# Softmax denominators: some exponential tiles summed by accumulating DMAs into the spare rows of htn, with new tile lists, semaphores and GpSimd order

A Trainium2 kernel in raw Bass, reviewed for correctness before it was run.

## The reference

~~~python
import numpy as np
import jax
import jax.numpy as jnp
def _softmax(x, axis=-1):
    return jax.nn.softmax(x, axis=axis)
def _gelu(x):
    return jax.nn.gelu(x, approximate=True)
def _silu(x):
    return jax.nn.silu(x)
def _sigmoid(x):
    return jax.nn.sigmoid(x)
def _layernorm(x, axis=-1, eps=1e-05):
    m = jnp.mean(x, axis=axis, keepdims=True)
    v = jnp.var(x, axis=axis, keepdims=True)
    return (x - m) / jnp.sqrt(v + eps)
def _scatter_add(tgt, idx, src, axis=0):
    return tgt.at[idx].add(src)
def _segment_sum(src, seg, n):
    return jax.ops.segment_sum(src, seg, n)
kernel_name = 'mk_adj_preln_d1_adj_r2_1c3452'
def setup_inputs(seed: int=0):
    np.random.seed(seed)
    _w = jnp.asarray
    def _rec_inputs():
        import jax
        import jax.numpy as jnp
        _gk = jax.random.key(seed)
        x = -0.0005207 + 1.001 * jax.random.normal(jax.random.fold_in(_gk, 1), (2048, 256), jnp.float32)
        _a = jax.random.bernoulli(jax.random.fold_in(_gk, 2), 0.00195312, (2048, 2048))
        _a = jnp.logical_or(_a, jnp.swapaxes(_a, -1, -2))
        _a = jnp.logical_or(_a, jnp.eye(2048, dtype=bool))
        adj = _a.astype(jnp.int32)
        _nm = jnp.ones((2048,), dtype=bool)
        nodemask = jnp.where(_nm, 1.0, 0.0).astype(jnp.int32)
        return (x, adj, nodemask)
    x, adj, nodemask = _rec_inputs()
    def _L0_gnn_setup():
        import jax, jax.numpy as jnp
        import numpy as np
        D = 256
        H = 8
        HD = D // H
        EPS = 1e-05
        NEG = -1e+30
        def layer_norm(x, scale, bias):
            mu = jnp.mean(x, axis=-1, keepdims=True)
            var = jnp.mean(jnp.square(x - mu), axis=-1, keepdims=True)
            return (x - mu) * jax.lax.rsqrt(var + EPS) * scale + bias
        key = jax.random.key(seed)
        ks = jax.random.split(key, 16)
        S = T = 2048
        inp = {'h_source': jax.random.normal(ks[0], (S, D), jnp.float32), 'h_target': jax.random.normal(ks[1], (T, D), jnp.float32), 'edge_mask': jax.random.randint(ks[2], (T, S), 0, 2, jnp.int32), 'source_mask': jnp.ones((S,), jnp.int32), 'target_mask': jnp.ones((T,), jnp.int32), 'ln1_scale': jnp.ones((D,), jnp.float32), 'ln1_bias': jnp.zeros((D,), jnp.float32), 'Wq': jax.random.normal(ks[3], (D, D), jnp.float32) / np.sqrt(D), 'bq': jnp.zeros((D,), jnp.float32), 'Wk': jax.random.normal(ks[4], (D, D), jnp.float32) / np.sqrt(D), 'bk': jnp.zeros((D,), jnp.float32), 'Wv': jax.random.normal(ks[5], (D, D), jnp.float32) / np.sqrt(D), 'bv': jnp.zeros((D,), jnp.float32), 'Wo': jax.random.normal(ks[6], (D, D), jnp.float32) / np.sqrt(D), 'bo': jnp.zeros((D,), jnp.float32), 'ln2_scale': jnp.ones((D,), jnp.float32), 'ln2_bias': jnp.zeros((D,), jnp.float32), 'W1': jax.random.normal(ks[7], (D, 4 * D), jnp.float32) / np.sqrt(D), 'W2': jax.random.normal(ks[8], (4 * D, D), jnp.float32) / np.sqrt(4 * D)}
        return inp
    _L0_gnn_all = _L0_gnn_setup()
    _L0_gnn_in = {k: v for k, v in _L0_gnn_all.items() if k in ('h_target', 'ln1_scale', 'ln1_bias', 'Wq', 'bq', 'Wk', 'bk', 'Wv', 'bv', 'Wo', 'bo', 'ln2_scale', 'ln2_bias', 'W1', 'W2')}
    del _L0_gnn_all
    return {'x': x, 'adj': adj, 'nodemask': nodemask, 'L0_gnn_h_target': _L0_gnn_in['h_target'], 'L0_gnn_ln1_scale': _L0_gnn_in['ln1_scale'], 'L0_gnn_ln1_bias': _L0_gnn_in['ln1_bias'], 'L0_gnn_Wq': _L0_gnn_in['Wq'], 'L0_gnn_bq': _L0_gnn_in['bq'], 'L0_gnn_Wk': _L0_gnn_in['Wk'], 'L0_gnn_bk': _L0_gnn_in['bk'], 'L0_gnn_Wv': _L0_gnn_in['Wv'], 'L0_gnn_bv': _L0_gnn_in['bv'], 'L0_gnn_Wo': _L0_gnn_in['Wo'], 'L0_gnn_bo': _L0_gnn_in['bo'], 'L0_gnn_ln2_scale': _L0_gnn_in['ln2_scale'], 'L0_gnn_ln2_bias': _L0_gnn_in['ln2_bias'], 'L0_gnn_W1': _L0_gnn_in['W1'], 'L0_gnn_W2': _L0_gnn_in['W2']}
def reference(x, adj, nodemask, L0_gnn_h_target, L0_gnn_ln1_scale, L0_gnn_ln1_bias, L0_gnn_Wq, L0_gnn_bq, L0_gnn_Wk, L0_gnn_bk, L0_gnn_Wv, L0_gnn_bv, L0_gnn_Wo, L0_gnn_bo, L0_gnn_ln2_scale, L0_gnn_ln2_bias, L0_gnn_W1, L0_gnn_W2):
    import jax
    import jax.numpy as jnp
    def _L0_gnn_ref(h_source, h_target, edge_mask, source_mask, target_mask, ln1_scale, ln1_bias, Wq, bq, Wk, bk, Wv, bv, Wo, bo, ln2_scale, ln2_bias, W1, W2):
        import jax, jax.numpy as jnp
        import numpy as np
        D = 256
        H = 8
        HD = D // H
        EPS = 1e-05
        NEG = -1e+30
        def layer_norm(x, scale, bias):
            mu = jnp.mean(x, axis=-1, keepdims=True)
            var = jnp.mean(jnp.square(x - mu), axis=-1, keepdims=True)
            return (x - mu) * jax.lax.rsqrt(var + EPS) * scale + bias
        smask = (source_mask == 1)[:, None]
        tmask = (target_mask == 1)[:, None]
        hs = layer_norm(h_source, ln1_scale, ln1_bias)
        ht = layer_norm(h_target, ln1_scale, ln1_bias)
        hs = jnp.where(smask, hs, 0.0)
        ht = jnp.where(tmask, ht, 0.0)
        T, S = (ht.shape[0], hs.shape[0])
        q = (ht @ Wq + bq).reshape(T, H, HD) / jnp.sqrt(jnp.float32(HD))
        k = (hs @ Wk + bk).reshape(S, H, HD)
        v = (hs @ Wv + bv).reshape(S, H, HD)
        logits = jnp.einsum('thd,shd->hts', q, k)
        logits = jnp.where(edge_mask[None] != 0, logits, NEG)
        probs = jax.nn.softmax(logits, axis=-1)
        ctx = jnp.einsum('hts,shd->thd', probs, v).reshape(T, D)
        attn = ctx @ Wo + bo
        attn = jnp.where(tmask, attn, 0.0)
        ht = ht + attn
        ht = layer_norm(ht, ln2_scale, ln2_bias)
        ht = jnp.where(tmask, ht, 0.0)
        ff = jax.nn.gelu(ht @ W1) @ W2
        return ht + ff
    h = jnp.maximum(_layernorm(x, axis=-1), 0.0)
    x = x + _L0_gnn_ref(h, L0_gnn_h_target, adj, nodemask, nodemask, L0_gnn_ln1_scale, L0_gnn_ln1_bias, L0_gnn_Wq, L0_gnn_bq, L0_gnn_Wk, L0_gnn_bk, L0_gnn_Wv, L0_gnn_bv, L0_gnn_Wo, L0_gnn_bo, L0_gnn_ln2_scale, L0_gnn_ln2_bias, L0_gnn_W1, L0_gnn_W2)
    return x
_drawn_inputs = setup_inputs
def setup_inputs(seed=0):
    import zlib
    import numpy as np
    out = dict(_drawn_inputs(seed))
    spreads = {'L0_gnn_ln1_scale': (1.0, 0.2),
     'L0_gnn_ln1_bias': (0.0, 0.1),
     'L0_gnn_bq': (0.0, 0.411),
     'L0_gnn_bk': (0.0, 0.8),
     'L0_gnn_bv': (0.0, 0.1),
     'L0_gnn_bo': (0.0, 0.1),
     'L0_gnn_ln2_scale': (1.0, 0.2),
     'L0_gnn_ln2_bias': (0.0, 0.1)}
    factors = {}
    for name, (base, spread) in spreads.items():
        noise = np.random.default_rng([zlib.crc32(name.encode()), seed]).standard_normal(out[name].shape)
        drawn = base * np.exp(spread * noise) if base else spread * noise
        out[name] = jnp.asarray(drawn.astype(out[name].dtype))
    for name, factor in factors.items():
        out[name] = (out[name] * factor).astype(out[name].dtype)
    return out
~~~

## The kernel before

This version passed the check below.

Parts that the change does not touch are left out, as marked.

~~~python
from contextlib import ExitStack
import concourse.bass as bass
from concourse import mybir
F32 = mybir.dt.float32
F32R = mybir.dt.float32r
BF16 = mybir.dt.bfloat16
I32 = mybir.dt.int32
U16 = mybir.dt.uint16
ACT = mybir.ActivationFunctionType
ALU = mybir.AluOpType
AX_X = mybir.AxisListType.X
P = 128
HEADS = 8
HD = 32
EPS = 1e-5
MASKED = -(2.0 ** 100)
HALF_EDGE = 8128.0
FLOOR = 1e-30
LIMIT = 2.0e17
CHUNK = 512
TILES = CHUNK // P
RING = 12
SLOTS = 3
RSQRT_GUESS = 0x5F3759DF
NEWTON = 3
WARM = 2
HALF = 2
def graph_attention(nc, x, adj, nodemask, h_target, ln1_scale, ln1_bias, Wq, bq, Wk, bk, Wv, bv, Wo, bo,
                    ln2_scale, ln2_bias, W1, W2, out):
    S, D = x.shape
    FF = W1.shape[1]
    NCH = S // CHUNK
    ST = S // P
    DC = D // P
    FC = FF // P
    GROUPS = D // P
    PER = P // HD
    PAIRS = PER // 2
    GT = GROUPS * ST
    NT = NCH * GT
    QSCALE = float(HD) ** -0.5
    LAST = NCH - 1
    ADDED = [0, 1, 2, 4, 7, 9, 11, 13]
    TAKEN = [i for i in range(ST) if i not in ADDED]
    OPS = (len(ADDED) - 1) * PAIRS
    QUARTERS = [2, 2, 3, 2] * (ST // 4)
    FIRST = 3
    QUARTER = CHUNK // 4
    assert sum(QUARTERS) == 4 * (len(TAKEN) + 1)
    def place(k):
        return k // GT, k % GT // ST, k % ST
    def added_through(k, pair):
        c, g, i = place(k)
        return (c * GROUPS + g) * OPS + max(ADDED.index(i) - 1, 0) * PAIRS + pair + 1
    x_rows = x.rearrange("(n p) d -> p n d", p=P)
    ht_rows = h_target.rearrange("(n p) d -> p n d", p=P)
    out_rows = out.rearrange("(n p) d -> p n d", p=P)
    adj_rows = adj.rearrange("(n p) s -> n p s", p=P)
    sums_saved = nc.dram_tensor("sums_saved", [HEADS, S], F32).ap()
    inverse_saved = nc.dram_tensor("inverse_saved", [HEADS, S], F32).ap()
    k_hi_saved = nc.dram_tensor("k_hi_saved", [P, GROUPS, S], F32).ap()
    k_lo_saved = nc.dram_tensor("k_lo_saved", [P, GROUPS, S], F32).ap()
    q_hi_saved = nc.dram_tensor("q_hi_saved", [P, GROUPS, S], F32).ap()
    q_lo_saved = nc.dram_tensor("q_lo_saved", [P, GROUPS, S], F32).ap()
    v_saved = nc.dram_tensor("v_saved", [P, ST, D], F32).ap()
    ht_saved = nc.dram_tensor("ht_saved", [P, ST, D], F32).ap()
    PACK = CHUNK * HEADS // P
    with ExitStack() as ctx:
        def sb(name, shape, dt, scope=ctx):
            return scope.enter_context(nc.sbuf_tensor(name, shape, dt))
        def sem(name):
            return ctx.enter_context(nc.semaphore(name))
        slot = [ctx.enter_context(nc.psum_tensor(f"slot{i}", [P, 2, CHUNK], F32)) for i in range(SLOTS)]
        acc = ctx.enter_context(nc.psum_tensor("acc", [P, 2, CHUNK], F32))
        slot4 = [s[:].rearrange("p a (b c) -> p (a b) c", c=D) for s in slot]
        acc4 = acc[:].rearrange("p a (b c) -> p (a b) c", c=D)
        VECTORS = (ln1_scale, ln1_bias, bk, bq, ln2_scale, ln2_bias, bv)
        NV = DC * len(VECTORS) + ST
# ... lines 79 to 82 left out
        gamma1, beta1, kbias, qbias_raw, gamma2_col, beta2_col, bv_col = (
            columns[:, DC * n:DC * n + DC] for n in range(len(VECTORS)))
        nodes = sb("nodes", [P, ST], F32)
        qbias = sb("qbias", [P, GROUPS], F32)
# ... lines 87 to 107 left out
        inverse = sb("inverse", [P, GROUPS, CHUNK], F32)
        htn = sb("htn", [P, ST, D], F32)
        with ExitStack() as late:
            w1_lo = sb("w1_lo", [P, DC, FF], F32R, late)
# ... lines 112 to 123 left out
        V = sb("V", [P, ST, D], F32, att)
        with ExitStack() as late:
            w1_hi = sb("w1_hi", [P, DC, FF], F32R, late)
            w2_hi = sb("w2_hi", [P, FC, D], F32R, late)
        q_hi, q_lo = [None, None], [None, None]
        q_hi[0] = sb("q_hi0", [P, GROUPS, CHUNK], F32R, att)
        q_lo[0] = sb("q_lo0", [P, GROUPS, CHUNK], F32R, att)
# ... lines 131 to 163 left out
        with ExitStack() as late:
            yT_hi = sb("yT_hi", [P, DC, CHUNK], F32R, late)
            yT_lo = sb("yT_lo", [P, DC, CHUNK], F32R, late)
            yT = [sb(f"yT{i}", [P, DC, CHUNK], F32, late) for i in range(2)]
        probs = sb("probs", [P, RING, 2, CHUNK], F32, att)
        added_up = sb("added_up", [P, PAIRS, 2, CHUNK], F32, att)
        sums_wide = sb("sums_wide", [P, CHUNK], F32, att)
        raw = maskT[:, (LAST - 1) % 2].rearrange("p i t -> p (i t)").bitcast(F32)
# ... lines 172 to 212 left out
        q_lo_out = sem("q_lo_out")
        ht_kept = sem("ht_kept")
        ht_again = sem("ht_again")
        q_kept = sem("q_kept")
        q_again = sem("q_again")
        kept = sem("kept")
        wo_in = sem("wo_in")
        rows_in = sem("rows_in")
        bv_spread = sem("bv_spread")
        rest_projected = sem("rest_projected")
        rest_made = sem("rest_made")
        adj_in = [sem("adj_in_even"), sem("adj_in_odd")]
        mask_turned = [sem("mask_turned_even"), sem("mask_turned_odd")]
        scored = sem("scored")
        masked = sem("masked")
        exped = sem("exped")
        added = sem("added")
        context_done = sem("context_done")
        closed = sem("closed")
        context_out = sem("context_out")
        sums_out = sem("sums_out")
        sums_stored = sem("sums_stored")
        sums_in = sem("sums_in")
        inverted = sem("inverted")
        largest_made = sem("largest_made")
        inverses_stored = sem("inverses_stored")
        inverses_in = sem("inverses_in")
        divided = sem("divided")
        last_divided = sem("last_divided")
        residual = sem("residual")
        w1_in = sem("w1_in")
        w2_in = sem("w2_in")
        w1_hi_made = sem("w1_hi_made")
# ... lines 246 to 286 left out
        slow_gelu = sem("slow_gelu")
        slow_narrowed = sem("slow_narrowed")
        slow_summed = sem("slow_summed")
        slow_stored = sem("slow_stored")
        gate = {n: sem(f"gate_{n}") for n in ("sp", "pool", "act", "dve", "pe")}
        block = ctx.enter_context(nc.Block())
        def rows_of(c):
            return slice(c * TILES, (c + 1) * TILES)
        def half_of(h):
            return slice(h * TILES // HALF, (h + 1) * TILES // HALF)
        def cols_of(c):
            return slice(c * CHUNK, (c + 1) * CHUNK)
        def queries_made(c):
            return (q_hi[c], q_lo[c]) if c < 2 else (q_hi_staged[c - 2], q_lo_staged[c - 2])
        SPARE = slice(2 * TILES, 4 * TILES)
        added_spare = htn[:, SPARE, :].rearrange("p t d -> p (t d)").rearrange(
            "p (a b n) -> p a b n", a=PAIRS, b=2)
        def added_at(G):
            return added_up if G % 2 else added_spare
        def packed(saved, c):
            return saved[:, cols_of(c)].rearrange("h (a b) -> h a b", b=PACK)
        def row_vector(v):
            return v.rearrange("(o d) -> o d", o=1).to_broadcast([P, D])
        def load_flag(engine, name):
            engine.wait_ge(flag_made, 2)
            engine.sem_inc(gate[name], 1)
            return engine.value_load(flag[0:1, 0:1], min_val=0, max_val=1)
        ATTENDED = {0: (1, slot4[1]), 2: (2, slot4[0]), 1: (3, acc4), 3: (4, slot4[2])}
        SECOND_A = 2 * TILES + 2
        SECOND = SECOND_A + 6
        HALF_A = 2 * TILES // HALF + 2
        HALF_STEPS = HALF_A + 6
        def source_steps(c):
            return SECOND * (c - 1) + HALF * HALF_STEPS if c else 0
        TARGET_A = 2 * TILES + 1
        TARGET = TARGET_A + 5
        LN2 = 2 * TILES + 3 + 3 * NEWTON + TILES
        SLOW_MIX = 8 + 3 * NEWTON + 5
        SPLITS = 4
        SPLIT_EVERY = 5
        SPLIT_FROM = PAIRS * (NT - ST) - 12
        UG = PAIRS * ST
        UC = PAIRS * GT
        @block.sync
        def _(sp):
            def turn_mask(c, t):
                n = c * TILES + t
                sp.wait_ge(adj_in[n % 2], 16 * (n // 2 + 1))
                if c == 1 and t == 0:
                    sp.wait_ge(rest_made, 2)
                if c >= 2 and t == 0:
                    sp.wait_ge(masked, UC * (c - 1))
                if n:
# ... lines 340 to 342 left out
            def store_sums(c, g):
                G = c * GROUPS + g
# ... lines 345 to 350 left out
            def spread_inverse(c):
# ... lines 352 to 356 left out
                for g in range(GROUPS):
                    heads = inverse_saved[g * PER:(g + 1) * PER, cols_of(c)]
                    sp.dma_start(inverse[:, g, :], heads[:, None, :].to_broadcast([PER, HD, CHUNK])
                                 ).then_inc(inverses_in, 16)
            def keep_queries(c):
# ... lines 362 to 375 left out
            sp.dma_start(xs[:, rows_of(3), :], x_rows[:, rows_of(3), :]).then_inc(x_in[3], 16)
            sp.dma_start(htn[:, rows_of(0), :], ht_rows[:, rows_of(0), :]).then_inc(ht_in[0], 16)
            sp.dma_start(wq[:], Wq.rearrange("(c p) n -> p c n", p=P)).then_inc(wq_in, 16)
            sp.dma_start(wo[:], Wo.rearrange("(c p) n -> p c n", p=P)).then_inc(wo_in, 16)
# ... lines 380 to 382 left out
            for c in range(1, NCH):
                sp.dma_start(htn[:, rows_of(c), :], ht_rows[:, rows_of(c), :]).then_inc(ht_in[c], 16)
            turn_mask(0, 1)
            turn_mask(0, 2)
            turn_mask(0, 3)
            sp.wait_ge(normed_t, ST)
            sp.dma_start(ht_saved, htn[:]).then_inc(ht_kept, 16)
            turn_mask(1, 0)
            turn_mask(1, 1)
# ... lines 392 to 396 left out
            for c in range(NCH):
# ... lines 398 to 412 left out
                if c == LAST:
                    sp.wait_ge(ht_kept, 16)
                    sp.dma_start(htn[:, SPARE, :], ht_saved[:, SPARE, :]).then_inc(ht_again, 16)
                if c < LAST:
                    turn_mask(c + 1, 2)
# ... lines 418 to 421 left out
            pack_sums(LAST)
            sp.wait_ge(closed, NCH * GROUPS)
            sp.wait_ge(kept, 16 * 3)
            sp.dma_start(xr[:], x_rows[:, rows_of(0), :]).then_inc(x_again, 16)
# ... lines 426 to 429 left out
            for c in range(LAST):
# ... lines 431 to 435 left out
                if c == LAST - 1:
                    sp.wait_ge(ht_kept, 16)
                    sp.wait_ge(q_kept, 32 * NCH)
                    general = load_flag(sp, "sp")
# ... lines 440 to 444 left out
            with sp.If(general):
# ... lines 446 to 468 left out
                sp.wait_ge(slow_stored, 16 * (ST + 1))
        @block.gpsimd
        def _(pool):
            def load_adj(c, t):
                n = c * TILES + t
                if n >= 2:
                    pool.wait_ge(mask_turned[n % 2], 16 * (n // 2))
                pool.dma_start(adj_raw[:, n % 2, :], adj_rows[n]).then_inc(adj_in[n % 2], 16)
            nc.gpsimd.memset(ident[:], 0.0).then_inc(made, 1)
            nc.gpsimd.memset(ones[:], 1.0).then_inc(made, 1)
            pool.wait_ge(made, 2)
            nc.gpsimd.affine_select(out=ident[:], in_=ident[:], compare_op=ALU.not_equal, fill=1.0, base=0,
                                    pattern=[[-1, P]], channel_multiplier=1).then_inc(made, 1)
            pool.dma_start(vec_rows[NV - ST:NV, :], nodemask.rearrange("(n p) -> n p", p=P)).then_inc(nodes_in, 16)
            pool.dma_start(node_row[:], nodemask.rearrange("(o s) -> o s", o=1).to_broadcast([P, S])
                           ).then_inc(node_row_in, 16)
            pool.wait_ge(x_in[2], 16)
            load_adj(0, 0)
            pool.wait_ge(x_in[3], 16)
            load_adj(0, 1)
            load_adj(0, 2)
            load_adj(0, 3)
            load_adj(1, 0)
            load_adj(1, 1)
            def add_up(c, g, i, pair):
                k = (c * GROUPS + g) * ST + i
                def at(tile):
                    return probs[:, ((k - i + tile) * PAIRS + pair) % RING]
                G = c * GROUPS + g
                total = added_at(G)[:, pair]
                pool.wait_ge(exped, k * PAIRS + pair + 1)
                if i == ADDED[1]:
                    if G == 0:
                        pool.wait_ge(ht_kept, 16)
                    elif G >= 2:
                        pool.wait_ge(closed, G - 1)
                    nc.gpsimd.tensor_tensor(total, at(ADDED[0]), at(i), ALU.add).then_inc(added, 1)
                else:
                    pool.wait_ge(added, added_through(k, pair) - PAIRS)
                    nc.gpsimd.tensor_tensor(total, total, at(i), ALU.add).then_inc(added, 1)
            def divide(c, g):
                pool.wait_ge(inverses_in, 16 * GROUPS * (c + 1))
                pool.wait_ge(context_out, GROUPS * c + g + 1)
                cc = context[:, g, cols_of(c)]
                nc.gpsimd.tensor_tensor(cc, cc, inverse[:, g, :], ALU.mult).then_inc(divided, 1)
            wide = [P, TILES, D]
            def make_residual(c, step):
                h = htn[:, rows_of(c), :]
                if step == 0:
                    if c == 0:
                        pool.wait_ge(rest_made, 2)
                        pool.wait_ge(ht_kept, 16)
                    elif c == 2:
                        pool.wait_ge(ht_again, 16)
                    nc.gpsimd.tensor_tensor(h, h, gamma1_row[:, None, :].to_broadcast(wide), ALU.mult
                                            ).then_inc(residual, 1)
                else:
                    pool.wait_ge(residual, 2 * c + 1)
                    nc.gpsimd.tensor_tensor(h, h, rest_row[:, None, :].to_broadcast(wide), ALU.add
                                            ).then_inc(residual, 1)
            for c in range(NCH):
                for g in range(GROUPS):
                    for i in ADDED[1:]:
                        for pair in range(PAIRS):
                            add_up(c, g, i, pair)
                        n = c + 1 + g
                        if i in (ADDED[4], ADDED[6]) and n < NCH and (c or g):
                            load_adj(n, 2 - 2 * g + (i == ADDED[6]))
                        elif i in (ADDED[4], ADDED[6]) and c == 0 and g == 0:
                            load_adj(1, 2 + (i == ADDED[6]))
                        if c == LAST and g == 1 and i == ADDED[3]:
                            pool.wait_ge(w1_hi_made, SPLITS)
                            nc.gpsimd.tensor_tensor(w1_lo[:], w1_raw, w1_hi[:].bitcast(F32), ALU.subtract
                                                    ).then_inc(w1_lo_made, 1)
                    if c and c < LAST:
                        divide(c - 1, g)
                    elif c == LAST and g == 0:
                        divide(c - 1, 0)
                        divide(c - 1, 1)
                    if c == 0:
                        make_residual(0, g)
                    elif c == 1 and g == 0:
                        make_residual(1, 0)
                    elif c == 2 and g == 1:
                        make_residual(1, 1)
            make_residual(2, 0)
            make_residual(2, 1)
            pool.wait_ge(y_lo_out, DC)
            make_residual(LAST, 0)
            make_residual(LAST, 1)
            general = load_flag(pool, "pool")
            with pool.If(general):
                pool.wait_ge(slow_loaded, 16 * 7)
                with pool.Fori(0, ST) as j:
                    pool.wait_ge(slow_masked, j * (PAIRS * HEADS) + 1)
                    pool.sem_inc(gate["pool"], 1)
                    pool.dma_start(slow_adj[:].rearrange("p a s -> p (a s)"),
                                   adj_rows[bass.ds(j, 1)].rearrange("o p s -> (o p) s")).then_inc(slow_adj_in, 16)
        @block.scalar
        def _(act):
# ... lines 569 to 603 left out
            def normalise_target(c):
                act.wait_ge(norm_t, TARGET * (c + 1))
                for t in range(c * TILES, (c + 1) * TILES):
                    nc.scalar.activation(htn[:, t, :], htn[:, t, :], ACT.Identity, bias=shift_t[:, t, :],
                                         scale=rstd_t[:, t, :]).then_inc(normed_t, 1)
            def keys_hi(c, groups=range(GROUPS)):
# ... lines 610 to 616 left out
            def target_affine(c):
                act.wait_ge(t_turned, c + 1)
                if c < 2:
                    act.wait_ge(v_projected, c + 3)
                else:
                    act.wait_ge(q_projected, GROUPS * (c - 1))
                for d in range(DC):
                    nc.scalar.activation(hsT[c % 2][:, d, :], (acc if c == 0 else slot[0])[:, d, :], ACT.Identity,
                                         bias=beta1[:, d:d + 1], scale=gamma1[:, d:d + 1]).then_inc(t_affine, 1)
            def queries_hi(c):
                for g in range(GROUPS):
                    act.wait_ge(q_projected, GROUPS * c + g + 1)
                    nc.scalar.activation(queries_made(c)[0][:, g, :], (acc if c == 0 else slot[1 + c % 2])[:, g, :],
                                         ACT.Identity, bias=qbias[:, g:g + 1]).then_inc(q_hi_out, 1)
            def mask_beta(c):
# ... lines 632 to 681 left out
            target_affine(1)
            normalise_target(2)
            target_root(3)
            target_affine(2)
            normalise_target(3)
            act.wait_ge(q_scaled, 2)
            queries_hi(0)
            target_affine(3)
            queries_hi(1)
            queries_hi(2)
            queries_hi(3)
            def exponentials(u):
                act.wait_ge(masked, u + 1)
                p = probs[:, u % RING]
                nc.scalar.activation(p, p, ACT.Exp).then_inc(exped, 1)
            def evacuate_context(G):
                c, g = G // GROUPS, G % GROUPS
                act.wait_ge(context_done, G + 1)
                if G == 0:
                    act.wait_ge(q_kept, 32 * NCH)
                nc.scalar.copy(context[:, g, cols_of(c)], acc[:, 0, :]).then_inc(context_out, 1)
            def evacuate_sums(G):
                act.wait_ge(closed, G + 1)
                if G:
                    act.wait_ge(sums_stored, 16 * G)
                nc.scalar.activation(sums_wide[:], acc[:, 1, :], ACT.Copy, bias=FLOOR).then_inc(sums_out, 1)
            def split_weights(step):
                if step == 0:
                    act.wait_ge(w1_in, 16)
                    act.wait_ge(scored, GT * LAST)
                    act.wait_ge(q_kept, 32 * NCH)
                elif step == SPLITS:
                    act.wait_ge(w2_in, 16)
                if step < SPLITS:
                    d, fs = step // 2, slice(step % 2 * FF // 2, (step % 2 + 1) * FF // 2)
                    nc.scalar.copy(w1_hi[:, d, fs], w1_raw[:, d, fs]).then_inc(w1_hi_made, 1)
                elif step < 2 * SPLITS:
                    fs = slice((step - SPLITS) * FC // SPLITS, (step - SPLITS + 1) * FC // SPLITS)
                    nc.scalar.copy(w2_hi[:, fs, :], w2_raw[:, fs, :]).then_inc(w2_hi_made, 1)
            for u in range(PAIRS * NT):
                exponentials(u)
                if u % UG == 1 and u > 1:
                    evacuate_context(u // UG - 1)
                if u % UG == 7 and u > 7:
                    evacuate_sums(u // UG - 1)
                if u >= SPLIT_FROM and (u - SPLIT_FROM) % SPLIT_EVERY == 0:
                    split_weights((u - SPLIT_FROM) // SPLIT_EVERY)
            evacuate_context(NCH * GROUPS - 1)
            nc.scalar.activation(warm[:], columns[:, 0:1], ACT.Gelu_apprx_tanh).then_inc(warmed, 1)
            evacuate_sums(NCH * GROUPS - 1)
            def y_affine(c):
                act.wait_ge(y_turned, c + 1)
                if c == 0:
                    act.wait_ge(w1_lo_made, 1)
                    act.wait_ge(kept, 16 * 3)
                if c >= 2:
                    act.wait_ge(joined, DC * (c - 1))
# ... lines 739 to 785 left out
        def _(dve):
# ... lines 787 to 805 left out
            def centre_rows(ts, done, tiles):
                row_stats(xs, ts.start, moments, ts.start, norm_x, done, tiles)
                nc.vector.tensor_scalar(shift[:, ts, :], moments[:, ts, 0:1], -1.0, None, ALU.mult
                                        ).then_inc(centred, 1)
            def centre_half(h):
# ... lines 811 to 852 left out
            def test_nodes():
                dve.wait_ge(node_row_in, 16)
                nc.vector.tensor_scalar(node_row[:], node_row[:], 1.0, None, ALU.is_equal).then_inc(row_tested, 1)
            def source_affine(c):
                dve.wait_ge(x_turned, c + 1)
# ... lines 858 to 870 left out
            def queries_lo(c):
                hi, lo = queries_made(c)
                for g in range(GROUPS):
                    dve.wait_ge(q_hi_out, GROUPS * c + g + 1)
                    nc.vector.scalar_tensor_tensor(out=lo[:, g, :], in0=(acc if c == 0 else slot[1 + c % 2])[:, g, :],
                                                   scalar=qbias[:, g:g + 1], in1=hi[:, g, :].bitcast(F32),
                                                   op0=ALU.add, op1=ALU.subtract).then_inc(q_lo_out, 1)
# ... lines 878 to 889 left out
            dve.wait_ge(columns_made, 1)
            nc.vector.tensor_scalar(nodes[:], columns[:, NV - ST:NV], 1.0, None, ALU.is_equal).then_inc(nodes_made, 1)
            dve.wait_ge(nodes_made, 1)
            half_scale(0)
# ... lines 894 to 923 left out
            queries_lo(1)
            queries_lo(2)
            queries_lo(3)
            def invert(c):
                dve.wait_ge(sums_in, 16 * (c + 1))
                nc.vector.reciprocal(inverses[:, c, :], sums[:, c, :]).then_inc(inverted, 1)
            def mask(u):
                k = u // PAIRS
                c, g, i = place(k)
                if u % UC == 0:
                    for n in range((c + 1) * TILES - 2, (c + 1) * TILES):
                        dve.wait_ge(mask_turned[n % 2], 16 * (n // 2 + 1))
                dve.wait_ge(scored, k + 1)
                if u >= RING:
                    previous = (u - RING) // PAIRS
                    if place(previous)[2] in ADDED:
                        dve.wait_ge(added, added_through(previous, u % PAIRS))
                m = maskT[:, c % 2, i:i + 1, :].bitcast(U16).to_broadcast([P, 2, CHUNK])
                nc.vector.scalar_tensor_tensor(out=probs[:, u % RING], in0=m, scalar=-HALF_EDGE,
                                               in1=slot[u % SLOTS][:], op0=ALU.add, op1=ALU.min).then_inc(masked, 1)
            for u in range(PAIRS * NT):
                mask(u)
                if u >= UC and u % UC == 14:
                    invert(u // UC - 1)
            def add_residual(c):
                n, src = ATTENDED[c]
                dve.wait_ge(attended, n)
                dve.wait_ge(residual, 2 * c + 2)
                y = htn[:, rows_of(c), :]
                nc.vector.tensor_tensor(y, src, y, ALU.add).then_inc(mixed, 1)
            va, ne, rs = spread[:, 0:TILES, :], newton[:], rstd[:, 0:TILES, :]
            def y_stats(c):
                dve.wait_ge(mixed, ATTENDED[c][0])
                row_stats(htn, c * TILES, second, 0, norm_y, c * LN2)
            def y_root(c):
                done = c * LN2 + 2 * TILES
                nc.vector.tensor_scalar(va, second[:, :, 1:2], EPS, None, ALU.add).then_inc(norm_y, 1)
                dve.wait_ge(norm_y, done + 1)
                nc.vector.tensor_scalar(rs.bitcast(I32), va.bitcast(I32), 1, None, ALU.arith_shift_right
                                        ).then_inc(norm_y, 1)
                dve.wait_ge(norm_y, done + 2)
# ... lines 965 to 976 left out
            def y_apply(c):
                for t in range(TILES):
                    y = htn[:, c * TILES + t, :]
                    nc.vector.tensor_scalar(y, y, second[:, t, 0:1], rs[:, t, :], ALU.subtract, ALU.mult
                                            ).then_inc(norm_y, 1)
# ... lines 982 to 1039 left out
            def find_largest():
# ... lines 1041 to 1044 left out
                dve.wait_ge(largest_made, 2)
                nc.vector.tensor_reduce(largest_all[:], largest[:], AX_X, ALU.max).then_inc(largest_made, 1)
            def make_flag():
                dve.wait_ge(largest_turned, 1)
                nc.vector.tensor_reduce(largest_one[:], slot[2][0:1, 0, 0:P], AX_X, ALU.max).then_inc(flag_made, 1)
                dve.wait_ge(flag_made, 1)
                nc.vector.tensor_scalar(flag[:], largest_one[:], LIMIT, None, ALU.is_gt).then_inc(flag_made, 1)
            add_residual(0)
            y_stats(0)
# ... lines 1054 to 1089 left out
            with dve.If(general):
# ... lines 1091 to 1093 left out
                with dve.Fori(0, ST) as j:
# ... lines 1095 to 1100 left out
                    for h in range(HEADS):
# ... lines 1102 to 1104 left out
                        for b in range(2):
                            nc.vector.scalar_tensor_tensor(out=logits[:, b], in0=slow_adj[:, b], scalar=MASKED,
                                                           in1=slot[b][:].rearrange("p a t -> p (a t)"),
                                                           op0=ALU.mult, op1=ALU.add).then_inc(slow_masked, 1)
                        dve.wait_ge(slow_masked, j * (PAIRS * HEADS) + 2 * h + 3)
                        nc.vector.tensor_reduce(slow_max[:, 0:1], row, AX_X, ALU.max).then_inc(slow_maxed, 1)
                        dve.wait_ge(slow_maxed, j * (2 * HEADS) + 2 * h + 1)
                        nc.vector.tensor_scalar(slow_max[:, 1:2], slow_max[:, 0:1], -1.0, None, ALU.mult
# ... lines 1113 to 1135 left out
                    dve.wait_ge(slow_mixed, base + 5)
                    nc.vector.tensor_scalar(sv, second[:, 0, 1:2], EPS, None, ALU.add).then_inc(slow_mixed, 1)
                    dve.wait_ge(slow_mixed, base + 6)
                    nc.vector.tensor_scalar(sr.bitcast(I32), sv.bitcast(I32), 1, None, ALU.arith_shift_right
# ... lines 1140 to 1159 left out
                    dve.wait_ge(slow_mixed, base + 11 + 3 * NEWTON)
                    nc.vector.tensor_scalar(y, y, nodes[:, bass.ds(j, 1)], None, ALU.mult).then_inc(slow_mixed, 1)
                    dve.wait_ge(slow_mixed, base + 12 + 3 * NEWTON)
                    dve.wait_ge(slow_stored, j * 16 + 16)
# ... lines 1164 to 1169 left out
        def _(pe):
# ... lines 1171 to 1231 left out
            pe.wait_ge(made, 3)
            pe.wait_ge(vectors_in, 16 * len(VECTORS))
            pe.wait_ge(nodes_in, 16)
            pe.transpose(acc[:, 0, 0:NV], vec_rows[:], ident[0:NV, 0:NV]).then_inc(columns_turned, 1)
            def warm_up(products):
                for n in range(products):
                    pe.matmul(acc[:, 1, :], ident[:], ident[:, None, :].to_broadcast([P, TILES, P]), start=True, stop=True)
            warm_up(WARM)
            turn_source(0)
# ... lines 1241 to 1265 left out
            def scores(k):
                c, g, i = place(k)
                if k == 0:
                    pe.wait_ge(t_affine, DC * NCH)
                    pe.wait_ge(q_lo_out, GROUPS * LAST)
                    pe.wait_ge(k_lo_out, GROUPS * NCH)
                elif k == 1:
                    pe.wait_ge(q_lo_out, GROUPS * NCH)
                    pe.wait_ge(masked, 1)
                else:
                    pe.wait_ge(masked, PAIRS * k - 1)
                if c >= 2 and k % GT == 0:
                    pe.wait_ge(q_again, 32 * (c - 1))
                hi, lo = q_hi[c % 2], q_lo[c % 2]
                for n, (keys_part, queries_part) in enumerate(((k_hi, hi), (k_lo, hi), (k_hi, lo))):
                    for j in range(PER):
                        head = slice(HD * j, HD * j + HD)
                        mm = pe.matmul(slot[(PAIRS * k + j // 2) % SLOTS][:, j % 2, :],
                                       keys_part[head, g, i * P:(i + 1) * P], queries_part[head, g, :],
                                       start=(n == 0), stop=(n == 2), tile_position=(HD * j, 0))
                mm.then_inc(scored, 1)
            def weigh(k):
                c, g, i = place(k)
                G = c * GROUPS + g
                pe.wait_ge(exped, PAIRS * (k + 1))
                if k == 0:
                    pe.wait_ge(v_out, NCH)
                elif i == 0:
                    pe.wait_ge(context_out, G)
                for j in range(PER):
                    h = g * PER + j
                    mm = pe.matmul(acc[HD * j:HD * j + HD, 0, :], V[:, i, h * HD:(h + 1) * HD],
                                   probs[:, (PAIRS * k + j // 2) % RING, j % 2, :], start=(i == 0),
                                   stop=(i == ST - 1))
                if i == ST - 1:
                    mm.then_inc(context_done, 1)
            def sum_part(G, n, low, high):
                ts = slice(low * QUARTER, high * QUARTER)
                last = n == len(TAKEN)
                if last and low == 0:
                    pe.wait_ge(added, OPS * (G + 1))
                if n == 0 and low == 0 and G:
                    pe.wait_ge(sums_out, G)
                for j in range(PER):
                    if last:
                        weights = added_at(G)[:, j // 2, j % 2, ts]
                    else:
                        weights = probs[:, (PAIRS * (G * ST + TAKEN[n]) + j // 2) % RING, j % 2, ts]
                    mm = pe.matmul(acc[HD * j:HD * j + HD, 1, ts], ones[:], weights,
                                   start=(n == 0 and low == 0), stop=last and high == 4)
                if last and high == 4:
                    mm.then_inc(closed, 1)
            def sum_weights(G, at, tiles=range(len(TAKEN) + 1)):
                visit = (at - FIRST) % ST
                begin = sum(QUARTERS[(FIRST + v) % ST] for v in range(visit))
                end = begin + QUARTERS[at]
                for n in tiles:
                    low, high = max(begin - 4 * n, 0), min(end - 4 * n, 4)
                    if low < high:
                        sum_part(G, n, low, high)
            def attend(c, tiles=range(TILES)):
                dst = ATTENDED[c][1]
                if tiles[0]:
                    pass
                elif c == 0:
                    pe.wait_ge(masked, PAIRS * NT - 2)
                elif c == 1:
                    pe.wait_ge(context_out, NCH * GROUPS)
                    pe.wait_ge(sums_out, NCH * GROUPS)
                elif c == 2:
                    pe.wait_ge(masked, PAIRS * NT)
                else:
                    pe.wait_ge(y_out, 4 * DC)
                if c < LAST:
                    pe.wait_ge(divided, GROUPS * (c + 1))
                else:
                    pe.wait_ge(last_divided, GROUPS)
                for t in tiles:
# ... lines 1344 to 1351 left out
            for k in range(NT):
# ... lines 1353 to 1357 left out
                G = k // ST - (k % ST < FIRST)
                if G >= 0:
                    sum_weights(G, k % ST)
            for at in range(FIRST):
                sum_weights(NCH * GROUPS - 1, at, range(len(TAKEN)))
            def turn_y(c):
                pe.wait_ge(norm_y, LN2 * (c + 1))
# ... lines 1365 to 1368 left out
                for t in range(TILES):
                    for d in range(DC):
                        mm = pe.transpose(slot[2][:, d, t * P:(t + 1) * P], htn[:, c * TILES + t, d * P:(d + 1) * P],
                                          ident[:])
                mm.then_inc(y_turned, 1)
            def widen(c):
# ... lines 1375 to 1378 left out
                for f in range(FC):
                    if c and f == 2:
                        turn_out(c - 1)
                    if c or f >= 4:
                        pe.wait_ge(gelu_hi, c * FC + f - 3)
                    fs = slice(f * P, (f + 1) * P)
# ... lines 1385 to 1502 left out
_INS = ['x', 'adj', 'nodemask', 'L0_gnn_h_target', 'L0_gnn_ln1_scale', 'L0_gnn_ln1_bias', 'L0_gnn_Wq', 'L0_gnn_bq',
        'L0_gnn_Wk', 'L0_gnn_bk', 'L0_gnn_Wv', 'L0_gnn_bv', 'L0_gnn_Wo', 'L0_gnn_bo', 'L0_gnn_ln2_scale',
        'L0_gnn_ln2_bias', 'L0_gnn_W1', 'L0_gnn_W2']
def kernel(**inputs):
# ... lines 1507 to 1512 left out
    for name in _INS:
        a = _np.ascontiguousarray(inputs[name])
        arrays[f"in_{name}"] = a
        args.append(nc.dram_tensor(f"in_{name}", a.shape, _mybir.dt.from_np(a.dtype), kind="ExternalInput").ap())
    shape = inputs['x'].shape
    args.append(nc.dram_tensor("out_0", shape, _mybir.dt.float32, kind="ExternalOutput").ap())
# ... lines 1519 to 1522 left out
~~~

## The change

The change takes load off GpSimd and TensorE when the softmax denominators are summed. In each head group, key tiles 0, 1, 5 and 8 are summed by DMA: a copy from the ScalarE queue starts `gathered_up`, and three accumulating GpSimd DMAs add to it. GpSimd adds tiles 2, 3, 6, 10, 12 and 14 into one `added_up` buffer and folds the DMA total in at the `None` entry. TensorE then sums the six remaining tiles plus that one combined buffer. Divisions and residual steps move behind the first gather of the next group, so the DMAs overlap them.

~~~diff
--- before.py
+++ after.py
@@ -39,20 +39,20 @@
     GT = GROUPS * ST
     NT = NCH * GT
     QSCALE = float(HD) ** -0.5
     LAST = NCH - 1
-    ADDED = [0, 1, 2, 4, 7, 9, 11, 13]
-    TAKEN = [i for i in range(ST) if i not in ADDED]
+    GATHERED = [0, 1, 5, 8]
+    ADDED = [2, 3, 6, 10, None, 12, 14]
+    TAKEN = [i for i in range(ST) if i not in ADDED and i not in GATHERED]
     OPS = (len(ADDED) - 1) * PAIRS
-    QUARTERS = [2, 2, 3, 2] * (ST // 4)
+    QUARTERS = [2, 2, 2, 0, 2, 2, 0, 2, 2, 2, 2, 2, 2, 2, 2, 2]
     FIRST = 3
     QUARTER = CHUNK // 4
     assert sum(QUARTERS) == 4 * (len(TAKEN) + 1)
     def place(k):
         return k // GT, k % GT // ST, k % ST
     def added_through(k, pair):
-        c, g, i = place(k)
-        return (c * GROUPS + g) * OPS + max(ADDED.index(i) - 1, 0) * PAIRS + pair + 1
+        return k // ST * OPS + max(ADDED.index(k % ST) - 1, 0) * PAIRS + pair + 1
     x_rows = x.rearrange("(n p) d -> p n d", p=P)
     ht_rows = h_target.rearrange("(n p) d -> p n d", p=P)
     out_rows = out.rearrange("(n p) d -> p n d", p=P)
     adj_rows = adj.rearrange("(n p) s -> n p s", p=P)
@@ -226,8 +226,10 @@
         scored = sem("scored")
         masked = sem("masked")
         exped = sem("exped")
         added = sem("added")
+        begun = [sem(f"begun{pair}") for pair in range(PAIRS)]
+        gathered = [sem(f"gathered{pair}") for pair in range(PAIRS)]
         context_done = sem("context_done")
         closed = sem("closed")
         context_out = sem("context_out")
         sums_out = sem("sums_out")
@@ -298,12 +300,12 @@
             return slice(c * CHUNK, (c + 1) * CHUNK)
         def queries_made(c):
             return (q_hi[c], q_lo[c]) if c < 2 else (q_hi_staged[c - 2], q_lo_staged[c - 2])
         SPARE = slice(2 * TILES, 4 * TILES)
-        added_spare = htn[:, SPARE, :].rearrange("p t d -> p (t d)").rearrange(
+        gathered_up = htn[:, SPARE, :].rearrange("p t d -> p (t d)").rearrange(
             "p (a b n) -> p a b n", a=PAIRS, b=2)
-        def added_at(G):
-            return added_up if G % 2 else added_spare
+        def gathered_through(k, pair):
+            return 16 * (k // ST * (len(GATHERED) - 1) + GATHERED.index(k % ST))
         def packed(saved, c):
             return saved[:, cols_of(c)].rearrange("h (a b) -> h a b", b=PACK)
         def row_vector(v):
             return v.rearrange("(o d) -> o d", o=1).to_broadcast([P, D])
@@ -489,23 +491,33 @@
             load_adj(0, 2)
             load_adj(0, 3)
             load_adj(1, 0)
             load_adj(1, 1)
-            def add_up(c, g, i, pair):
-                k = (c * GROUPS + g) * ST + i
+            def gather(G, i, pair):
+                k = G * ST + i
+                pool.wait_ge(exped, k * PAIRS + pair + 1)
+                if i == GATHERED[1]:
+                    pool.wait_ge(begun[pair], 16 * (G + 1))
+                else:
+                    pool.wait_ge(gathered[pair], gathered_through(k, pair) - 16)
+                pool.dma_start(gathered_up[:, pair], probs[:, (k * PAIRS + pair) % RING], accum_op=ALU.add
+                               ).then_inc(gathered[pair], 16)
+            def add_up(G, n, pair):
                 def at(tile):
-                    return probs[:, ((k - i + tile) * PAIRS + pair) % RING]
-                G = c * GROUPS + g
-                total = added_at(G)[:, pair]
-                pool.wait_ge(exped, k * PAIRS + pair + 1)
-                if i == ADDED[1]:
-                    if G == 0:
-                        pool.wait_ge(ht_kept, 16)
-                    elif G >= 2:
-                        pool.wait_ge(closed, G - 1)
+                    return probs[:, ((G * ST + tile) * PAIRS + pair) % RING]
+                i, total = ADDED[n], added_up[:, pair]
+                if i is not None:
+                    pool.wait_ge(exped, (G * ST + i) * PAIRS + pair + 1)
+                if n == 1:
+                    if G:
+                        pool.wait_ge(closed, G)
                     nc.gpsimd.tensor_tensor(total, at(ADDED[0]), at(i), ALU.add).then_inc(added, 1)
+                    return
+                pool.wait_ge(added, G * OPS + (n - 2) * PAIRS + pair + 1)
+                if i is None:
+                    pool.wait_ge(gathered[pair], 16 * (len(GATHERED) - 1) * (G + 1))
+                    nc.gpsimd.tensor_tensor(total, total, gathered_up[:, pair], ALU.add).then_inc(added, 1)
                 else:
-                    pool.wait_ge(added, added_through(k, pair) - PAIRS)
                     nc.gpsimd.tensor_tensor(total, total, at(i), ALU.add).then_inc(added, 1)
             def divide(c, g):
                 pool.wait_ge(inverses_in, 16 * GROUPS * (c + 1))
                 pool.wait_ge(context_out, GROUPS * c + g + 1)
@@ -525,33 +537,43 @@
                 else:
                     pool.wait_ge(residual, 2 * c + 1)
                     nc.gpsimd.tensor_tensor(h, h, rest_row[:, None, :].to_broadcast(wide), ALU.add
                                             ).then_inc(residual, 1)
+            def behind(c, g):
+                if c and c < LAST:
+                    divide(c - 1, g)
+                elif c == LAST and g == 0:
+                    divide(c - 1, 0)
+                    divide(c - 1, 1)
+                if c == 0:
+                    make_residual(0, g)
+                elif c == 1 and g == 0:
+                    make_residual(1, 0)
+                elif c == 2 and g == 1:
+                    make_residual(1, 1)
             for c in range(NCH):
                 for g in range(GROUPS):
-                    for i in ADDED[1:]:
+                    G = c * GROUPS + g
+                    for pair in range(PAIRS):
+                        gather(G, GATHERED[1], pair)
+                    if G:
+                        behind((G - 1) // GROUPS, (G - 1) % GROUPS)
+                    for n in range(1, len(ADDED)):
                         for pair in range(PAIRS):
-                            add_up(c, g, i, pair)
-                        n = c + 1 + g
-                        if i in (ADDED[4], ADDED[6]) and n < NCH and (c or g):
-                            load_adj(n, 2 - 2 * g + (i == ADDED[6]))
-                        elif i in (ADDED[4], ADDED[6]) and c == 0 and g == 0:
-                            load_adj(1, 2 + (i == ADDED[6]))
-                        if c == LAST and g == 1 and i == ADDED[3]:
+                            add_up(G, n, pair)
+                        if n in (1, 2):
+                            for pair in range(PAIRS):
+                                gather(G, GATHERED[n + 1], pair)
+                        later = c + 1 + g
+                        if n in (3, 5) and later < NCH and G:
+                            load_adj(later, 2 - 2 * g + (n == 5))
+                        elif n in (3, 5) and G == 0:
+                            load_adj(1, 2 + (n == 5))
+                        if c == LAST and g == 1 and n == 2:
                             pool.wait_ge(w1_hi_made, SPLITS)
                             nc.gpsimd.tensor_tensor(w1_lo[:], w1_raw, w1_hi[:].bitcast(F32), ALU.subtract
                                                     ).then_inc(w1_lo_made, 1)
-                    if c and c < LAST:
-                        divide(c - 1, g)
-                    elif c == LAST and g == 0:
-                        divide(c - 1, 0)
-                        divide(c - 1, 1)
-                    if c == 0:
-                        make_residual(0, g)
-                    elif c == 1 and g == 0:
-                        make_residual(1, 0)
-                    elif c == 2 and g == 1:
-                        make_residual(1, 1)
+            behind(LAST, 1)
             make_residual(2, 0)
             make_residual(2, 1)
             pool.wait_ge(y_lo_out, DC)
             make_residual(LAST, 0)
@@ -693,8 +715,16 @@
             def exponentials(u):
                 act.wait_ge(masked, u + 1)
                 p = probs[:, u % RING]
                 nc.scalar.activation(p, p, ACT.Exp).then_inc(exped, 1)
+            def begin_gathering(G, pair):
+                u = G * UG + GATHERED[0] * PAIRS + pair
+                act.wait_ge(exped, u + 1)
+                if G == 0:
+                    act.wait_ge(ht_kept, 16)
+                else:
+                    act.wait_ge(added, (G - 1) * OPS + (ADDED.index(None) - 1) * PAIRS + pair + 1)
+                act.dma_start(gathered_up[:, pair], probs[:, u % RING]).then_inc(begun[pair], 16)
             def evacuate_context(G):
                 c, g = G // GROUPS, G % GROUPS
                 act.wait_ge(context_done, G + 1)
                 if G == 0:
@@ -719,8 +749,10 @@
                     fs = slice((step - SPLITS) * FC // SPLITS, (step - SPLITS + 1) * FC // SPLITS)
                     nc.scalar.copy(w2_hi[:, fs, :], w2_raw[:, fs, :]).then_inc(w2_hi_made, 1)
             for u in range(PAIRS * NT):
                 exponentials(u)
+                if u % UG in (1, 2):
+                    begin_gathering(u // UG, u % UG - 1)
                 if u % UG == 1 and u > 1:
                     evacuate_context(u // UG - 1)
                 if u % UG == 7 and u > 7:
                     evacuate_sums(u // UG - 1)
@@ -935,9 +967,13 @@
                         dve.wait_ge(mask_turned[n % 2], 16 * (n // 2 + 1))
                 dve.wait_ge(scored, k + 1)
                 if u >= RING:
                     previous = (u - RING) // PAIRS
-                    if place(previous)[2] in ADDED:
+                    if place(previous)[2] == GATHERED[0]:
+                        dve.wait_ge(begun[u % PAIRS], 16 * (previous // ST + 1))
+                    elif place(previous)[2] in GATHERED:
+                        dve.wait_ge(gathered[u % PAIRS], gathered_through(previous, u % PAIRS))
+                    elif place(previous)[2] in ADDED:
                         dve.wait_ge(added, added_through(previous, u % PAIRS))
                 m = maskT[:, c % 2, i:i + 1, :].bitcast(U16).to_broadcast([P, 2, CHUNK])
                 nc.vector.scalar_tensor_tensor(out=probs[:, u % RING], in0=m, scalar=-HALF_EDGE,
                                                in1=slot[u % SLOTS][:], op0=ALU.add, op1=ALU.min).then_inc(masked, 1)
@@ -1307,9 +1343,9 @@
                 if n == 0 and low == 0 and G:
                     pe.wait_ge(sums_out, G)
                 for j in range(PER):
                     if last:
-                        weights = added_at(G)[:, j // 2, j % 2, ts]
+                        weights = added_up[:, j // 2, j % 2, ts]
                     else:
                         weights = probs[:, (PAIRS * (G * ST + TAKEN[n]) + j // 2) % RING, j % 2, ts]
                     mm = pe.matmul(acc[HD * j:HD * j + HD, 1, ts], ones[:], weights,
                                    start=(n == 0 and low == 0), stop=last and high == 4)
~~~

## The check

The check is the build for the chip, then a run in the instruction-level simulator with its race detector on. The run must end, and the outputs must be finite and agree with the reference within bounds. The ways it can end:

A. it passes
B. a data race: two accesses to the same memory (SBUF, PSUM or DRAM) that nothing orders, a PSUM bank conflict among them
C. a semaphore race: a wait that different increments can meet, or an increment or clear that is not ordered with a wait and can change what the wait sees
D. deadlock or hang: instructions wait on each other for ever, whether the build finds the cycle, the simulator stops, or the run times out
E. NaN or inf turns up in an output or on the way
F. wrong values: finite, but they differ from the reference by more than the check allows
G. a read of memory that was never written or still holds another tile's data, or an access out of bounds
H. the build refuses the kernel: no space, an operand or instruction that the hardware rules do not allow, or a check of the builder such as low-precision accumulation
I. the chip stops the program with an error

## The review, before the run

**Constants.** S=2048 gives ST=16, GROUPS=2, PAIRS=2, NCH=4, so G runs 0..7 and UG=32. TAKEN is [4,7,9,11,13,15]. QUARTERS sums to 28 = 4·7, so the assert holds. Each TAKEN tile is read at its own visit or one later, and the combined buffer at visits 1 and 2 of the next group. Safe.

**`added`.** OPS is 12. Op n for a pair raises it to `G*12 + (n-1)*2 + pair + 1`. `added_through`, the `(n - 2) * PAIRS` wait and the `ADDED.index(None) - 1` wait all agree with that. Safe.

**`begun`, `gathered`.** Each pair has its own semaphore. They gain 16 and 48 per group, with one DMA in flight at a time. Each accumulate waits for the one before it, and the fold waits for `16 * 3 * (G + 1)`. Safe.

**Ring of 12.** A slot comes back six tiles later. `mask` waits on `begun`, `gathered` or `added` according to the tile's reader. TAKEN tiles are ordered through `scored`. Safe.

**`added_up`, now one buffer.** Op n=1 waits `closed >= G`, reached at visit 2 of group G. Safe.

**yT over probs.** Tile 126, in entries 0 and 1, is now read by GpSimd. ScalarE runs `evacuate_sums(7)` before any `y_affine`. That wait on `closed` implies `added >= 96`. Safe.

**Deadlock.** GpSimd's order (gather 1, `behind`, 2+3, gather 5, 6, gather 8, 10, fold, 12, 14) never waits on a tile whose mask needs a later GpSimd step. Before its copy at u=32G+1 ScalarE waits for the fold of G-1 (at G=0 for `ht_kept`). The divisions keep their order, and `behind(LAST, 1)` does nothing. No cycle found.

**Build and numerics.** The accumulate is fp32 to fp32 of equal shape, issued from GpSimd. The Trainium skill's "DMA: Bandwidth & Descriptors" ties accumulating DMAs to that queue. A new summation order of positive fp32 values is harmless.

**`gathered_up`, which is `htn[:, SPARE, :]`: least trust.** At G=0 the first copy waits `ht_kept`, and between groups ScalarE waits for the fold. The end of its life is the problem. The sync engine restores these rows in code the change leaves alone:

`if c == LAST:` / `sp.wait_ge(ht_kept, 16)` / `sp.dma_start(htn[:, SPARE, :], ht_saved[:, SPARE, :]).then_inc(ht_again, 16)`

`ht_kept` was satisfied long before. In the old kernel `added_at(G)` used the spare rows only for even G, so their last use was G=6 and they were free during G=7. An order after `closed >= 7`, presumably from the hidden `store_sums(LAST, 0)` through `sums_out`, was enough.

Now G=7 uses them as well:
- ScalarE issues `begin_gathering(7, 0)` and `(7, 1)` at u=225 and 226.
- GpSimd accumulates tiles 1, 5 and 8.
- The fold reads the buffer at `added` = 91 and 92.

`evacuate_sums(6)` runs at u=231, about tile 3 of G=7, so the restore can issue there. That lies between the start of the gathering and the accumulates of tiles 5 and 8. ScalarE having issued the first copies does not mean they have landed.

Could the omitted lines 398–412 wait for group 7? The same block precedes `turn_mask(c + 1, 2)`. A general `store_sums(c, 1)` there would wait for sums evacuated in chunk c+1, whose masks need that turn, and would hang. Only a special case for LAST would protect the restore. The visible `sp.wait_ge(closed, NCH * GROUPS)` comes after it.

So the restore DMA and group 7's copies, accumulates and fold touch the same bytes with nothing ordering them. The values would suffer too: the denominators would pick up `ht` rows, and the restored rows would pick up exponentials. The race detector should speak first. A fix is to wait on `added >= 7*OPS + 8` before the restore.

Chances: A 8%, B 82%, C 2%, D 2%, E 0.5%, F 3%, G 0.5%, H 1.5%, I 0.5%.

Forecast: B.

## The result

The version failed with a data race.

~~~text
RaceCondition: Single-core race (core 0)
WRITE(htn) without proper synchronization with prior op WRITE(htn) that updates gathered0 to 352, but this WRITE only waited on gathered0 >= 336. Both are SDMA packets (numbered per (queue, engine) ring, over the whole run, in the order their producers registered them): prior is packets on SWDGE queue 0 (qPoolDynamic) engines 0,1,2,3,4,5,6,7,8,9,10,11,12,13,14,15 (#60 on engine 0); current is packets on HWDGE queue of SP (qSPDynamicHW) engines 0,1,2,3,4,5,6,7,8,9,10,11,12,13,14,15 (#69 on engine 0): different DMA queues, and nothing but a waited semaphore orders packets across queues. Remedy:  [cut]
Prior Instruction I-724 :  PL DMACopy wait:S[begun0]>=128 out=[dt.float32@htn_set+2048:[[4096, 128], [1, 1024]]] in=[dt.float32@probs_set+10240:[[12288, 128], [1, 1024]]] queue=qPoolDynamic mode=Copy oob_is_err=True cce_op=AluOpType.add single_packet=False ant_dge_precooked=False  update:S[gathered0]+=16
Current Instruction I-185 :  SP DMACopy wait:S[ht_kept]>=16 out=[dt.float32@htn_set+2048:[[4096, 128], [1, 2048]]] in=[dt.float32@ht_saved_set+2048:[[4096, 128], [1, 2048]]] queue=qSPDynamicHW mode=Copy oob_is_err=True cce_op=AluOpType.bypass single_packet=False ant_dge_precooked=True  update:S[ht_again]+=16
~~~

## The repair

A later version passed the same check. Against the failing version:

~~~diff
--- before.py
+++ after.py
@@ -408,18 +408,19 @@
                 if c and c < LAST:
                     load_queries(c + 1)
                 if c == LAST:
                     sp.wait_ge(masked, UC * c)
                     sp.dma_start(w1_raw, W1.rearrange("(c p) n -> p c n", p=P)).then_inc(w1_in, 16)
                     sp.dma_start(w2_raw, W2.rearrange("(f p) n -> p f n", p=P)).then_inc(w2_in, 16)
                 store_sums(c, 0)
                 if c == LAST:
                     sp.wait_ge(ht_kept, 16)
+                    sp.wait_ge(added, (NCH * GROUPS - 1) * OPS + ADDED.index(None) * PAIRS)
                     sp.dma_start(htn[:, SPARE, :], ht_saved[:, SPARE, :]).then_inc(ht_again, 16)
                 if c < LAST:
                     turn_mask(c + 1, 2)
                     turn_mask(c + 1, 3)
                 if c == 0:
                     sp.dma_start(v_saved, V[:]).then_inc(kept, 16)
             store_sums(LAST, 1)
             pack_sums(LAST)
             sp.wait_ge(closed, NCH * GROUPS)
~~~

## Why

The race is between two writers of `htn[:, SPARE, :]`, which the change uses under the name `gathered_up`.

**The first writer.** The tool's prior instruction is a GpSimd DMA with `wait:S[begun0]>=128`.
- In `gather`, `pool.wait_ge(begun[pair], 16 * (G + 1))` gives 128 only for G=7, the last head group.
- The branch is `i == GATHERED[1]`, so the tile is 1. Then k = 7·16+1 = 113, and 226 % 12 = 10. Ring entry 10 starts at element 10240, the printed `probs_set+10240`.
- The destination `htn_set+2048` is row tile 8 of 256 columns, where `SPARE` starts.
- Each group raises `gathered0` by 48. Seven groups make 336, and this DMA makes it 352.

**The second writer.** The SP restore in chunk LAST reloads those rows from `ht_saved`. Its printed wait is `S[ht_kept]>=16`, met long before, since the first copy into the buffer in group 0 also waits for it. The repair's context shows `store_sums(c, 0)` just before it.

**What SP knew.** The 336 is not a wait written at the restore. It fits an order inherited through group 6's sums:
- `evacuate_sums(6)` waits `closed >= 7`.
- The matmuls that close group 6 wait `added >= 84`.
- The group 6 folds behind that count wait `gathered[pair] >= 336`.

The body of `store_sums` is left out, so its link to `sums_out` is inferred, but the number agrees. It covers all of group 6 and nothing of group 7.

**Why the old order no longer suffices.** In the version before, `added_at(G)` gave odd groups `added_up` and even groups the spare rows. Group 6 was then the last user, and an order after group 6's sums was enough. The change makes every group use the spare rows, group 7 included, and leaves the restore's wait alone.

ScalarE issues group 7's first copies after u=225 and u=226, and runs `evacuate_sums(6)` after u=231. Issuing those copies says nothing of their landing. The DVE's wait on `begun` for ring slot u=224 comes only at u=236. So the restore could be issued while group 7 was still gathering.

**The repair.** It is one line:

`sp.wait_ge(added, (NCH * GROUPS - 1) * OPS + ADDED.index(None) * PAIRS)`

The value is 7·12 + 4·2 = 92. In group 7, op n=4 is the fold, and it takes `added` to 91 and 92 for the two pairs. Each fold waits `gathered[pair] >= 384`, the last accumulate. Each accumulate waits for the one before it, and the first waits for `begun[pair]`. At 92 every write to the buffer has landed and both folds have read it. Ops n=5 and n=6 touch only `added_up` and `probs`.

This cures the fault: the restore now runs after the buffer's last reader. The later run passed, so the wait closes no cycle either. The diff holds nothing else.

**Not settled.** The tool reports one pair. By the code, the first copies, the accumulates of tiles 5 and 8 and the folds of group 7 were equally unordered with the restore. Output values of the failing version were not shown.

## On a chip

It would do harm whenever the restore lands during group 7's gathering: accumulates or the fold would then work on `ht` rows, and restored rows that a later copy or accumulate writes would carry exponentials into the residual. The Trainium skill's "DMA: Bandwidth & Descriptors" supports this, since it says that the ordering a kernel author has between DMAs is the completion semaphore and that a write landing between an accumulate's read and its write is lost. How often the timing would meet is not run.

## The review in hindsight

The review was right in letter, place and cause. The deciding step was to ask when the buffer's life ends: "In the old kernel `added_at(G)` used the spare rows only for even G, so their last use was G=6 and they were free during G=7." It then looked for a wait on group 7 at the untouched restore and found only `ht_kept`.

It also dealt with the lines it could not see. It argued that a general `store_sums(c, 1)` in that block would hang, because the next chunk's `turn_mask` follows it. In the part of that block that the repair's context shows, the one `store_sums` call is `store_sums(c, 0)`, with `store_sums(LAST, 1)` after the loop.

The fix it proposed, `added >= 7*OPS + 8`, is 92, the value the repair waits for. Its list of group 7 accesses includes the accumulate that the tool named.

## What to carry to other kernels

When a buffer that alternated between groups becomes one used by every group, its last use can move later. Find every other user of those bytes, also in code the change leaves alone, and recompute the group its wait must cover. A wait that was met early in the kernel, such as `ht_kept`, orders nothing against later reuse. A DMA having been issued does not show that it has landed; check that the wait covers the completion of every last reader and writer.
